# A change to a kernel

A Trainium2 kernel in Tile for eight cores. Each change is traced through the code before it is run; then its result is given, and at the end why.

## The reference

~~~python
import numpy as np
import jax
import jax.numpy as jnp
def _softmax(x, axis=-1):
    return jax.nn.softmax(x, axis=axis)
def _gelu(x):
    return jax.nn.gelu(x, approximate=True)
def _silu(x):
    return jax.nn.silu(x)
def _sigmoid(x):
    return jax.nn.sigmoid(x)
def _layernorm(x, axis=-1, eps=1e-05):
    m = jnp.mean(x, axis=axis, keepdims=True)
    v = jnp.var(x, axis=axis, keepdims=True)
    return (x - m) / jnp.sqrt(v + eps)
def _scatter_add(tgt, idx, src, axis=0):
    return tgt.at[idx].add(src)
def _segment_sum(src, seg, n):
    return jax.ops.segment_sum(src, seg, n)
kernel_name = 'mk_prb_d1_jaxref_r4_eef77a'
def setup_float32(seed: int=0):
    np.random.seed(seed)
    _w = jnp.asarray
    def _L0_attn_setup():
        import jax, jax.numpy as jnp
        import numpy as np
        B, T, D, H = (2, 512, 256, 16)
        DH = D // H
        ROPE_BASE = 10000.0
        def _rope(Xh, cos, sin):
            x0 = Xh[..., 0::2]
            x1 = Xh[..., 1::2]
            r0 = cos * x0 - sin * x1
            r1 = sin * x0 + cos * x1
            return jnp.stack((r0, r1), axis=-1).reshape(Xh.shape)
        key = jax.random.key(0)
        ks = jax.random.split(key, 5)
        s = 1.0 / np.sqrt(D)
        return {'X': jax.random.normal(ks[0], (B, T, D), dtype=jnp.float32), 'W_q': jax.random.normal(ks[1], (D, D), dtype=jnp.float32) * s, 'W_k': jax.random.normal(ks[2], (D, D), dtype=jnp.float32) * s, 'W_v': jax.random.normal(ks[3], (D, D), dtype=jnp.float32) * s, 'W_o': jax.random.normal(ks[4], (D, D), dtype=jnp.float32) * s}
    _L0_attn_in = _L0_attn_setup()
    def _L0_ffn_setup():
        import jax, jax.numpy as jnp
        import numpy as np
        FP8_E4M3_MAX = 448.0
        def fake_quant_fp8(t):
            amax = jnp.max(jnp.abs(t))
            scale = FP8_E4M3_MAX / jnp.maximum(amax, 1e-12)
            q = (t * scale).astype(jnp.float8_e4m3fn).astype(jnp.float32)
            return q / scale
        key = jax.random.key(0)
        k1, k2, k3 = jax.random.split(key, 3)
        d_in, d_out = (256, 256)
        x = jax.random.normal(k1, (4, 2048, d_in), dtype=jnp.float32)
        weight = jax.random.normal(k2, (d_out, d_in), dtype=jnp.float32) * (1.0 / np.sqrt(d_in))
        bias = jax.random.normal(k3, (d_out,), dtype=jnp.float32) * 0.01
        return {'x': x, 'weight': weight, 'bias': bias}
    _L0_ffn_in = _L0_ffn_setup()
    _d = {'L0_attn_X': _L0_attn_in['X'], 'L0_attn_W_q': _L0_attn_in['W_q'], 'L0_attn_W_k': _L0_attn_in['W_k'], 'L0_attn_W_v': _L0_attn_in['W_v'], 'L0_attn_W_o': _L0_attn_in['W_o'], 'L0_ffn_weight': _L0_ffn_in['weight'], 'L0_ffn_bias': _L0_ffn_in['bias']}
    _x0 = _d['L0_attn_X']
    _d['L0_attn_X'] = jax.random.normal(jax.random.fold_in(jax.random.key(0), 1), (8, 512, 256), dtype=_x0.dtype)
    del _x0
    return _d
def reference_float32(L0_attn_X, L0_attn_W_q, L0_attn_W_k, L0_attn_W_v, L0_attn_W_o, L0_ffn_weight, L0_ffn_bias):
    def _L0_attn_ref(X, W_q, W_k, W_v, W_o):
        import jax, jax.numpy as jnp
        import numpy as np
        B, T, D, H = (2, 512, 256, 16)
        DH = D // H
        ROPE_BASE = 10000.0
        def _rope(Xh, cos, sin):
            x0 = Xh[..., 0::2]
            x1 = Xh[..., 1::2]
            r0 = cos * x0 - sin * x1
            r1 = sin * x0 + cos * x1
            return jnp.stack((r0, r1), axis=-1).reshape(Xh.shape)
        b, t, d = X.shape
        Q = X @ W_q.T
        K = X @ W_k.T
        V = X @ W_v.T
        Qh = Q.reshape(b, t, H, DH).transpose(0, 2, 1, 3)
        Kh = K.reshape(b, t, H, DH).transpose(0, 2, 1, 3)
        Vh = V.reshape(b, t, H, DH).transpose(0, 2, 1, 3)
        theta = ROPE_BASE ** (-2.0 * jnp.arange(DH // 2, dtype=jnp.float32) / DH)
        pos = jnp.arange(t, dtype=jnp.float32)
        angles = pos[:, None] * theta[None, :]
        cos = jnp.cos(angles).astype(Qh.dtype)
        sin = jnp.sin(angles).astype(Qh.dtype)
        Qr = _rope(Qh, cos, sin)
        Kr = _rope(Kh, cos, sin)
        scores = jnp.einsum('bhqd,bhkd->bhqk', Qr, Kr) * DH ** (-0.5)
        causal = jnp.triu(jnp.ones((t, t), dtype=bool), 1)
        neg = jnp.finfo(scores.dtype).min
        scores = jnp.where(causal[None, None], neg, scores)
        pattern = jax.nn.softmax(scores, axis=-1)
        heads = jnp.einsum('bhqk,bhkd->bhqd', pattern, Vh)
        out = heads.transpose(0, 2, 1, 3).reshape(b, t, d)
        return out @ W_o.T
    def _L0_ffn_ref(x, weight, bias):
        import jax, jax.numpy as jnp
        import numpy as np
        FP8_E4M3_MAX = 448.0
        def fake_quant_fp8(t):
            amax = jnp.max(jnp.abs(t))
            scale = FP8_E4M3_MAX / jnp.maximum(amax, 1e-12)
            q = (t * scale).astype(jnp.float8_e4m3fn).astype(jnp.float32)
            return q / scale
        xq = fake_quant_fp8(x)
        wq = fake_quant_fp8(weight)
        return jnp.einsum('bsd,od->bso', xq, wq) + bias
    x = L0_attn_X
    xn = _layernorm(x, axis=-1)
    x = x + _L0_attn_ref(xn, L0_attn_W_q, L0_attn_W_k, L0_attn_W_v, L0_attn_W_o) + _L0_ffn_ref(xn, L0_ffn_weight, L0_ffn_bias)
    return x
_drawn_inputs = setup_float32
def setup_float32(seed=0):
    import zlib
    import numpy as np
    out = dict(_drawn_inputs(seed))
    spreads = {}
    factors = {'L0_ffn_bias': 8.0}
    for name, (base, spread) in spreads.items():
        noise = np.random.default_rng([zlib.crc32(name.encode()), seed]).standard_normal(out[name].shape)
        drawn = base * np.exp(spread * noise) if base else spread * noise
        out[name] = jnp.asarray(drawn.astype(out[name].dtype))
    for name, factor in factors.items():
        out[name] = (out[name] * factor).astype(out[name].dtype)
    return out
def setup_inputs():
    return {k: jnp.asarray(v).astype(jnp.bfloat16) for k, v in setup_float32(0).items()}
def reference(**inputs):
    out = reference_float32(**{k: v.astype(jnp.float32) for k, v in inputs.items()})
    return jax.tree.map(lambda v: v.astype(jnp.bfloat16), out)
~~~

## The kernel

This version passes the check below. Parts that the changes do not touch are left out, as marked.

~~~python
import ml_dtypes
import numpy as np
import concourse.bass as bass
from concourse import mybir
from concourse.libnrt import PhysicalAddress, get_dma_mask_from_physical, logical_to_physical_core_id
BF = mybir.dt.bfloat16
F32 = mybir.dt.float32
I32 = mybir.dt.int32
I16 = mybir.dt.int16
ALU = mybir.AluOpType
ACT = mybir.ActivationFunctionType
AX = mybir.AxisListType
ENG = mybir.EngineType
P = 128
# ... lines 15 to 23 stand in the diff
        "L0_attn_X": (chip, None, None),
        "L0_attn_W_v": (chip, None),
        "L0_attn_W_o": (chip, None),
        "L0_ffn_weight": (chip, None),
    }
def _constants():
    ident = np.eye(P, dtype=np.float32)
    spread = np.zeros((P, 256), np.float32)
    for h in range(8):
        for d in range(DH):
            spread[16 * h + d, 32 * h + d] = 1.0
            spread[16 * h + (d ^ 1), 32 * h + 16 + d] = 1.0
    theta = 10000.0 ** (-2.0 * np.arange(DH // 2, dtype=np.float64) / DH)
    ang = np.arange(T, dtype=np.float64)[None, :] * theta[:, None]
    cos, sin = np.cos(ang), np.sin(ang)
    table = np.zeros((P, T), np.float32)
    for h in range(4):
        for d in range(DH):
            table[32 * h + d] = cos[d // 2]
            table[32 * h + 16 + d] = sin[d // 2] * (-1.0 if d % 2 == 0 else 1.0)
    pairsum = np.zeros((P, P), np.float32)
    for r in range(P):
# ... lines 46 to 79 stand in the diff
    x_d, out_d = ins["L0_attn_X"], outs[0]
    consts_d = nc.inline_tensor(_constants(), name="kconsts")
    with (
# ... lines 83 to 86 left out
        tc.psum_pool(name="po", bufs=1) as po,
        tc.manual_schedule(engines={ENG.PE, ENG.Activation, ENG.DVE, ENG.Pool, ENG.SP}),
    ):
# ... lines 90 to 96 stand in the diff
        src = {"q": ins["L0_attn_W_q"], "k": ins["L0_attn_W_k"]}
        def load_w(eng, n):
            eng.dma_start(out=wsb[n][:], in_=src[n].rearrange("(a p) d -> p a d", p=P))
# ... lines 100 to 102 left out
                in_=x_d[0, 256 * h : 256 * h + 256, :].rearrange("(j p) d -> p j d", p=P),
            )
        load_x(0)
# ... lines 106 to 112 stand in the diff
            nc.sync.dma_start(out=wst[32 * i : 32 * i + 32, :], in_=ins[n][:, :])
# ... lines 114 to 120 stand in the diff
        ones2 = sbt([2, P], F32, "ones2")
        epst = sbt([P, 1], F32, "epst")
        st6 = sbt([P, 4, 6], F32, "st6")
# ... lines 124 to 127 left out
        xn = sbt([P, 4, D], BF, "xn")
        xn32 = sbt([P, 4, D], F32, "xn32")
        xnT = sbt([P, 2, T], BF, "xnT")
        wkT, wqT = sbt([P, 2, 512], BF, "wkT"), sbt([P, 2, 512], BF, "wqT")
        vo = sbt([P, 2, 64], BF, "vo")
        vo_all = sbt([P, 8, 2, 64], BF, "vo_all")
        wf = sbt([P, 2, 32], BF, "wf")
        wf_all = sbt([P, 8, 2, 32], BF, "wf_all")
        qk = sbt([P, 4, 2, T], BF, "qk")
        qz = sbt([P, 4, 4, T], BF, "qz")
        kd = sbt([P, 4, T], BF, "kd")
        va = sbt([P, 4, NH, 17], BF, "va")
        pts = {
            (ph, p): sbt([P, 2, 384 if ph == 2 else 512], BF, f"pt{ph}_{p}") for ph in (1, 2, 3) for p in range(8)
        }
        am = sbt([P, 2], F32, "am")
        am1 = sbt([2, 1], F32, "am1")
        amall = sbt([2, 8, 1], F32, "amall")
        amg = sbt([2, 1], F32, "amg")
# ... lines 147 to 159 stand in the diff
        ext = sbt([P, 2, 2], F32, "ext")
        safe = sbt([P, 4], F32, "safe")
        votes = sbt([1, 1], F32, "votes")
        votes_all = sbt([1, 8, 1], F32, "votes_all")
        verdict = sbt([1, 1], I32, "verdict")
        on = sbt([P, 4, NH, DH], BF, "on")
        ot = sbt([P, 4, 2, 128], BF, "ot")
        res = [sbt([P, D], BF, f"res{j}") for j in range(4)]
        gath = [sbt([P, 8, D], BF, f"gath{j}") for j in range(4)]
        gath2 = [sbt([P, 8, D], BF, f"gath2_{j}") for j in range(4)]
        bank_a = po.tile([P, 512], F32, name="bank_a")
        bank_b = po.tile([P, 512], F32, name="bank_b")
        acc = {0: bank_a, 1: bank_b, 2: bank_a, (3, 0): bank_b, (3, 1): bank_a}
        nc.vector.memset(zeros[:], 0.0)
        nc.vector.memset(qz[:, 0:2], 0.0)
# ... lines 175 to 178 left out
        nc.gpsimd.memset(wq8[:], 0.0)
        nc.gpsimd.memset(qz[:, 2:4], 0.0)
        nc.gpsimd.memset(va[:, :, :, 16:17], 1.0)
        nc.gpsimd.tensor_copy(identf[:], ident)
        ops = {}
        ps = {}
        def op(name, *args):
            def add(fn):
                ops[name] = lambda: fn(*args)
                return fn
            return add
# ... lines 190 to 195 stand in the diff
            nc.tensor.matmul(bank_a[:, 272 : 272 + n], lhsT=zeros[:, 0:128], rhs=zeros[:, 0:n], start=True, stop=True)
        def ln_ops(h):
            js = slice(2 * h, 2 * h + 2)
            both = (2 * h, 2 * h + 1)
            @op(f"bn{h}")
            def _():
                for j in both:
                    nc.vector.bn_stats(st6[:, j, :], xs[:, j, :])
                for j in both:
                    nc.vector.bn_aggr(mv[:, j, :], st6[:, j, :])
            @op(f"rs{h}")
            def _():
                nc.scalar.activation(lnv[:, js], mv[:, js, 1], ACT.Ln, bias=epst[:])
                nc.scalar.activation(rstd[:, js], lnv[:, js], ACT.Exp, scale=-0.5)
            @op(f"xa{h}")
            def _():
                for j in both:
                    if ENGINE_OF.get(f"xa{h}") == "A":
                        nc.scalar.activation(
                            xn[:, j, :], xs[:, j, :], ACT.Identity, scale=rstd[:, j : j + 1], bias=nmr[:, j : j + 1]
                        )
                    else:
                        nc.vector.tensor_scalar(
                            xn[:, j, :], xs[:, j, :], mv[:, j, 0:1], rstd[:, j : j + 1], ALU.subtract, ALU.mult
                        )
            @op(f"nm{h}")
            def _():
                nc.vector.scalar_tensor_tensor(nmr[:, js], mv[:, js, 0], -1.0, rstd[:, js], ALU.mult, ALU.mult)
            for j in both:
                @op(f"x32{j}", j)
                def _(j):
                    nc.gpsimd.tensor_scalar(
                        xn32[:, j, :], xs[:, j, :], rstd[:, j : j + 1], nmr[:, j : j + 1], ALU.mult, ALU.add
# ... lines 229 to 244 stand in the diff
                t = ps[f"w{n}"] = pst.tile([P, 2, 512], F32, name="ps", tag="st")
                for dt in range(2):
                    for fo in range(2):
                        nc.tensor.matmul(
                            t[:, dt, fo * 256 : fo * 256 + 256],
                            lhsT=wsb[n][:, fo, dt * 128 : dt * 128 + 128], rhs=spread, start=True, stop=True,
                        )
            for e, cs in ((0, slice(0, 128)), (1, slice(128, 512))):
# ... lines 253 to 269 stand in the diff
            gc = slice(g * 128, g * 128 + 128)
            s = f"{g}{h}"
            def proj(out, wt):
                for dt in range(2):
                    nc.tensor.matmul(out, lhsT=wt[:, dt, gc], rhs=xnT[:, dt, ts], start=dt == 0, stop=dt == 1)
            if (g, h) == (0, 0):
                @op("kp00")
                def _():
                    proj(m_tile("kp00", (P, 2, 256))[:, 1, :], wkT)
                @op("kc00")
                def _():
                    nc.vector.tensor_tensor(qk[:, g, 1, ts], ps["kp00"][:, 1, :], tab, ALU.mult)
                @op("qp00")
                def _():
                    proj(m_tile("qp00", (P, 2, 256))[:, 0, :], wqT)
                @op("qm00")
                def _():
                    nc.vector.tensor_tensor(qk[:, g, 0, ts], ps["qp00"][:, 0, :], tab, ALU.mult)
            else:
                @op(f"kp{s}")
                def _():
                    t = m_tile(f"kp{s}", (P, 2, 256))
                    proj(t[:, 1, :], wkT)
                    proj(t[:, 0, :], wqT)
                @op(f"kc{s}")
                def _():
                    nc.vector.tensor_tensor(
                        qk[:, g, :, ts], ps[f"kp{s}"][:], tab.unsqueeze(1).to_broadcast([P, 2, 256]), ALU.mult
                    )
            @op(f"ks{s}")
            def _():
                nc.tensor.matmul(ps[f"kp{s}"][:, 0, :], lhsT=pairsum, rhs=qk[:, g, 1, ts], start=True, stop=True)
# ... lines 302 to 305 left out
        for e, r0 in (("a", 0), ("b", 2)):
            @op(f"qz00{e}", r0, e)
            def _(r0, e):
                for r in (r0, r0 + 1):
                    spread_q(nc.scalar.copy if ENGINE_OF[f"qz00{e}"] == "A" else nc.vector.tensor_copy, slice(0, 1), 0, r)
        for h, g0, g1 in QZ_BATCHES:
            @op(f"dz{h}{g0}", h, g0, g1)
            def _(h, g0, g1):
                for r in range(4):
                    spread_q(nc.sync.dma_start, slice(g0, g1), h, r)
        def v_ops(h):
            @op(f"v{h}")
            def _():
                t = m_tile(f"v{h}", (P, 2, 256))
                for a in range(2):
                    j = 2 * h + a
                    for dt in range(2):
                        nc.tensor.matmul(
                            t[:, a, :], lhsT=xnT[:, dt, j * 128 : j * 128 + 128], rhs=vo_all[:, :, dt, 0:32],
                            start=dt == 0, stop=dt == 1,
                        )
            ops[f"ve{h}"] = lambda: evacuate(
                f"ve{h}", va[:, 2 * h : 2 * h + 2, :, 0:16], ps[f"v{h}"][:].rearrange("p a (h d) -> p a h d", h=NH)
            )
        def attention_ops(ph, pair):
# ... lines 331 to 339 stand in the diff
                for c0, i, q0, n in blocks:
                    for a, h in enumerate(heads):
                        g = h // 4
                        nc.tensor.matmul(
                            t[:, a, c0 : c0 + n],
# ... lines 345 to 350 stand in the diff
            @op(f"m{ph}{pair}")
            def _():
                if ph == 1:
                    dg = pt[:].rearrange("p a (b c) -> p a b c", b=2)[:, :, :, 0:128]
                    pat = [[0, 2], [0, 2], [1, 128]]
                else:
                    dg = pt[:, :, ph * 128 : ph * 128 + 128]
                    pat = [[0, 2], [1, 128]]
# ... lines 359 to 375 stand in the diff
            nc.vector.tensor_reduce(am[64:96, 1:2], wst[64:96, :], AX.X, ALU.max, apply_absolute_value=True)
        @op("ax")
        def _():
            nc.vector.tensor_reduce(am[:, 0:1], xn32[:], AX.XY, ALU.max, apply_absolute_value=True)
        @op("ap")
        def _():
            t = m_tile("ap")
            nc.tensor.matmul(t[0:2, 0:128], lhsT=am[:], rhs=identf[:], start=True, stop=True)
# ... lines 384 to 390 stand in the diff
            nc.vector.tensor_scalar(amd[:], identf[0:2, 0:2], amg[:], None, ALU.mult)
        @op("sc2")
        def _():
            t = m_tile("sc2")
            nc.tensor.matmul(t[:, 0:2], lhsT=ones2[:], rhs=amd[:], start=True, stop=True)
        @op("sc3")
        def _():
            nc.vector.tensor_scalar(scl[:, 0:2], ps["sc2"][:, 0:2], 1e-12, 1.0 / FP8_MAX, ALU.max, ALU.mult)
            nc.vector.reciprocal(scl[:, 2:4], scl[:, 0:2])
            pair = scl[:, 0:4].rearrange("p (a b) -> p a b", a=2)
            nc.vector.tensor_tensor(scl[:, 4:6], pair[:, :, 0], pair[:, :, 1], ALU.mult)
        xscale, wscale = scl[:, 2:3], scl[:, 3:4]
        step, per_step = scl[:, 4:5], scl[:, 5:6]
        for j in range(4):
            ops[f"xp{j}"] = lambda j=j: nc.gpsimd.tensor_tensor(xpb[:, j, :], xs[:, j, :], biasb[:], ALU.add)
        def magic(e, b):
            nc.vector.tensor_single_scalar(e.bitcast(I16), b.bitcast(I16), 0x7F80, op=ALU.bitwise_and)
            nc.vector.tensor_scalar(e, e, MIN_NORMAL, ROUND_MAGIC, ALU.max, ALU.mult)
# ... lines 409 to 423 stand in the diff
            for dt in range(2):
                nc.tensor.matmul(
                    t[:, dt * 32 : dt * 32 + 32], lhsT=wq8[:, dt * 128 : dt * 128 + 128], rhs=ident[:, 64:96],
# ... lines 427 to 433 stand in the diff
            def _():
                nc.gpsimd.tensor_scalar(xb[:, js], xn32[:, js], xscale, 1.0, ALU.mult, ALU.mult)
            @op(f"qx{i}1")
            def _():
                magic(xe[:, js], xb[:, js])
            @op(f"qx{i}2")
            def _():
                nc.vector.scalar_tensor_tensor(xu[:, js], xn32[:, js], xscale, xe[:, js], ALU.mult, ALU.add)
            @op(f"qx{i}3")
            def _():
                eng = nc.gpsimd if ENGINE_OF[f"qx{i}3"] == "G" else nc.vector
# ... lines 445 to 458 stand in the diff
            nc.vector.reciprocal(rs[:, j, hs], o[:, :, 16])
            nc.vector.scalar_tensor_tensor(
                on[:, j, hs, :], o[:, :, 0:16], per_step, rs[:, j, hs].unsqueeze(2).to_broadcast([P, n, DH]),
# ... lines 462 to 470 stand in the diff
                    out, lhsT=xqT[:, dt, j * 128 : j * 128 + 128], rhs=wf_all[:, :, dt, :], start=dt == 0, stop=False
                )
        def wo(j, f, out):
            nc.tensor.matmul(out, lhsT=ot[:, j, f, :], rhs=vo_all[:, :, f, 32:64], start=False, stop=f == 1)
        def out_ops(j):
            @op(f"n{j}")
            def _():
# ... lines 478 to 488 stand in the diff
                out = ps[f"t{j}"][:, 0, :]
                ffn(j, out)
                for f in range(2):
                    wo(j, f, out)
            @op(f"r{j}")
            def _():
                nc.vector.scalar_tensor_tensor(res[j][:], ps[f"t{j}"][:, 0, :], step, xpb[:, j, :], ALU.mult, ALU.add)
        for j in range(3):
            out_ops(j)
        @op("n3a")
        def _():
# ... lines 500 to 510 stand in the diff
            ffn(3, out)
# ... lines 512 to 519 stand in the diff
        @op("r3")
        def _():
            nc.vector.scalar_tensor_tensor(res[3][:], ps["f3"][:, 0, :], step, xpb[:, 3, :], ALU.mult, ALU.add)
        @op("flA")
        def _():
            first = rs[:].rearrange("p j h -> p (j h)")[:, 0:56]
            nc.vector.tensor_reduce(ext[:, 0, 0:1], first, AX.X, ALU.min)
            nc.vector.tensor_reduce(ext[:, 1, 0:1], first, AX.X, ALU.max)
        @op("flB")
        def _():
            last = rs[:, 3, 8:16]
            nc.vector.tensor_reduce(ext[:, 0, 1:2], last, AX.X, ALU.min)
            nc.vector.tensor_reduce(ext[:, 1, 1:2], last, AX.X, ALU.max)
            nc.vector.tensor_single_scalar(safe[:, 0:2], ext[:, 0, :], SUM_LO, op=ALU.is_ge)
            nc.vector.tensor_single_scalar(safe[:, 2:4], ext[:, 1, :], SUM_HI, op=ALU.is_le)
        @op("flP")
        def _():
# ... lines 537 to 543 stand in the diff
                nc.vector.tensor_reduce(verdict[:], votes_all[:], AX.XY, ALU.add)
        def attend_with_max(h, j, on2):
            w = 128 * (j + 1)
            q = qz[:].rearrange("p g r t -> p (g r) t")[:, bass.ds(h, 1), j * 128 : j * 128 + 128].squeeze(1)
            k = kd[:, bass.ds(h // 4, 1), 0:w].squeeze(1)
            sp = pst.tile([P, 2, 512], F32, name="ps", tag="st")
# ... lines 550 to 556 left out
            nc.vector.tensor_single_scalar(mx[:], mx[:], -0.25, op=ALU.mult)
            pb = wk.tile([P, 512], BF, name="pb")
            nc.scalar.activation(pb[:, 0:w], sc[:, 0:w], ACT.Exp, scale=0.25, bias=mx[:])
            sm = wk.tile([P, 1], F32, name="sm")
            nc.vector.tensor_reduce(sm[:], pb[:, 0:w], AX.X, ALU.add)
            nc.vector.reciprocal(sm[:], sm[:])
            tp = pm.tile([P, 512], F32, name="ps", tag="m")
            for i in range(j + 1):
                nc.tensor.matmul(
                    tp[:, i * 128 : i * 128 + 128], lhsT=pb[:, i * 128 : i * 128 + 128], rhs=ident, start=True, stop=True
                )
            pt = wk.tile([P, 512], BF, name="ptf")
            nc.vector.tensor_copy(pt[:, 0:w], tp[:, 0:w])
            o = pm.tile([P, 512], F32, name="ps", tag="m")
            for i in range(j + 1):
                v = va[:, i, bass.ds(h, 1), 0:16].squeeze(1)
                nc.tensor.matmul(o[:, 0:16], lhsT=pt[:, i * 128 : i * 128 + 128], rhs=v, start=i == 0, stop=i == j)
            nc.vector.tensor_scalar(on2[:, j, bass.ds(h, 1), :].squeeze(1), o[:, 0:16], sm[:], per_step, ALU.mult, ALU.mult)
        def redo():
            on2 = sbt([P, 4, NH, DH], BF, "on2")
# ... lines 577 to 579 left out
            for j in range(4):
                tp = pm.tile([P, 512], F32, name="ps", tag="m")
                for f in range(2):
                    nc.tensor.matmul(
                        tp[:, f * 128 : f * 128 + 128],
                        lhsT=on2[:, j, 8 * f : 8 * f + 8, :].rearrange("p h e -> p (h e)"), rhs=ident, start=True, stop=True,
                    )
                ot2 = wk.tile([P, 2, 128], BF, name="ot2")
                nc.vector.tensor_copy(ot2[:], tp[:, 0:256].rearrange("p (f q) -> p f q", f=2))
                out = pm.tile([P, 512], F32, name="ps", tag="m")
                ffn(j, out[:, 0:256])
                for f in range(2):
                    nc.tensor.matmul(
                        out[:, 0:256], lhsT=ot2[:, f, :], rhs=vo_all[:, :, f, 32:64], start=False, stop=f == 1
# ... lines 594 to 625 stand in the diff
            x_round_ops(h)
            for g in range(4):
                qk_ops(g, h)
        spread_ops("k", wkT)
        spread_ops("q", wqT)
        for ph in (1, 2, 3):
# ... lines 632 to 638 stand in the diff
                    spin(int(name[1:]))
                else:
                    ops[name]()
# ... lines 642 to 644 left out
~~~

## The check

Each version is built for the chip and then run in the instruction-level simulator with its race detector on. The run must end, and the outputs must be finite and agree with the reference within bounds. A version can fail by a data race, a semaphore race, a deadlock, NaN or inf, wrong values, a read of memory that it has not written, or a refusal by the build. The simulator fills memory that was never written with NaN and refuses most reads of bytes that still belong to an earlier tile. Tile gives a tile its slot at its first write; tiles of one tag take their slots in the order in which the code first writes them, while other ready work may be reordered; a deadlock over slots is found when the kernel is built.

## Change 1, to the kernel above

~~~diff
--- before.py
+++ after.py
@@ -15,9 +15,10 @@
 NH, DH, T, D = 16, 16, 512, 256
 LN_EPS = 1e-5
 FP8_MAX = 448.0
-ROUND_MAGIC = 1.5 * 2.0**20
+ROUND_MAGIC = 1.5 * 2.0**4
 MIN_NORMAL = 2.0**-6
 SUM_LO, SUM_HI = 1e-20, 1e20
+MASKED = -1e30
 def input_shard_spec():
     chip = ("core_a", "core_b", "hbm")
     return {
@@ -46,34 +47,36 @@
         for c in range(P):
             if r // 32 == c // 32 and r % 16 == c % 16:
                 pairsum[r, c] = 1.0
-    return np.concatenate([ident, spread, pairsum, table], axis=1).astype(ml_dtypes.bfloat16)
+    key, query = np.arange(P)[:, None], np.arange(P)[None, :]
+    mask = np.where(key > query, MASKED, 0.0)
+    return np.concatenate([ident, spread, pairsum, table, mask], axis=1).astype(ml_dtypes.bfloat16)
 def _route_to_rank0(arm):
     rank = arm.logical % 8
     p0 = logical_to_physical_core_id(arm.logical - rank, arm.node_id_4, trn_type="TRN2")
     pa = PhysicalAddress.from_phys(p0, node_id=arm.node_id_4)
     return rank, pa, get_dma_mask_from_physical(arm.pa.phys, p0)
-def _arrivals_at_rank0(arm):
+def _arrivals_at_rank0(arm, r0, r1):
     n = 0
-    for r in range(1, 8):
+    for r in range(r0, r1):
         pr = logical_to_physical_core_id(arm.logical + r, arm.node_id_4, trn_type="TRN2")
         n += bin(get_dma_mask_from_physical(pr, arm.pa.phys)).count("1")
     return n
 QZ_BATCHES = ((0, 1, 2), (0, 2, 4), (1, 0, 2), (1, 2, 4))
 ORDER = """
 *240 *240 *240 *240 *240 *240 *240 *240 *240 *240 *240 *240 *240 *240 bn0 wk rs0 nm0 wq xa0 x320 wke0 bn1 wke1
-x321 ft0 vo aw xt0 voe xp3 wqe0 rs1 kp00 qp00 wqe1 xp2 kc00 qm00 ks00 vb nm1 kd00 qz00a xp0 kp20 xa1 qz00b
-kp30 x322 kc20 s11 x323 s10 kc30 e11 ks20 xp1 ax ks30 dz02 kd20 m11 kd30 ft1 e10 kp10 xt1 m10 kc10 ap ar ks10
-dz01 kp01 bc kd10 kp11 kc01 s16 kc11 s17 e16 ks01 ks11 dz10 kd01 e17 s14 kd11 m16 v1 e14 m17 sc1 s12 ve1 sc2
-s13 m14 e12 sc3 kp21 e13 gw s15 kc21 kp31 e15 m12 qw1 s23 kc31 ks21 gx0 s33 e23 kd21 qw2 ks31 dz12 e33 qx01
-s31 kd31 v0 qx02 e31 m33 s20 ve0 gx1 fw e20 s22 qx03 m15 w10 fwe w11 e22 s21 qx11 fb m13 w12 fx0 e21 qx12 s25
-m22 w13 m20 w14 fxe0 e25 s26 m21 w15 qx13 m31 w16 e26 w17 s27 m25 n0 m23 fx1 e27 s35 m26 fxe1 t0 w20 e35 m27
-s24 te0 n1 w21 f0 e24 m35 s32 r0 t1 m24 s36 e32 te1 snd0 w22 f1 e36 m32 s30 r1 w23 w24 e30 w25 m36 w26 w27 s34
-n2 st0 snd1 s37 m30 e34 t2 w30 te2 w31 w32 e37 w33 m34 f2 n3a w34 st1 r2 w35 m37 t3a w36 flA w37 snd2 te3a n3b
-f3a flB t3b te3b f3b flP r3 flE st2 snd3 st3 flG flV
+x321 ft0 vo wqe0 xt0 rs1 voe xp3 aw kp00 wqe1 qp00 kc00 xp0 qm00 ks00 xp2 kd00 kp20 qz00b nm1 kp30 x323 kc20
+qz00a s11 x322 kc30 xa1 ks20 s10 xp1 ax kd20 ks30 dz02 vb kd30 ft1 e10 kp10 xt1 e11 m10 kc10 ap ar m11 ks10
+dz01 kp01 kd10 bc kp11 kc01 s16 kc11 s17 e16 ks01 ks11 dz10 kd01 e17 s14 kd11 m16 v0 e14 m17 s12 sc1 kp21 ve0
+m14 e12 s13 kc21 sc2 w10 m12 s15 e13 sc3 ks21 w11 e15 w12 kd21 s32 gx0 gw kp31 m13 e32 qw s21 m15 w13 kc31 w14
+e21 fw s31 gx1 qx01 dz12 ks31 fwe s23 e31 m21 kd31 v1 fb qx02 m32 w15 e23 s20 m31 ve1 w16 w17 e20 qx03 s22 m23
+n1 fx0 e22 s30 m20 fxe0 w20 n0 w21 e30 m22 s24 w22 qx11 t1 t0 e24 w23 s27 m30 te0 qx12 f0 e27 m24 s26 r0 te1
+w24 m27 s25 qx13 e26 snd0 f1 e25 s36 m26 r1 fx1 m25 e36 s33 fxe1 w25 w26 w27 e33 s34 m36 st0 n2 snd1 w30 w31
+e34 s35 m33 t2 w32 e35 te2 w33 m34 s37 n3a f2 m35 st1 flA e370 w34 r2 w35 e371 w36 w370 t3a snd2 n3b *240 w371
+te3a f3a n3c flB t3b te3b f3b flP r3 st2 flE snd3 st3 flG flV
 """.split()
 ENGINE_OF = dict(item.split(":") for item in """
-xt0:A xa1:A xt1:V wke0:A wke1:A wqe0:V wqe1:A voe:V kd00:A kd01:V kd10:A kd11:V kd20:A kd21:V kd30:A kd31:V
-qz00a:V qz00b:V ve0:V ve1:V te0:V te1:V te2:V te3a:V te3b:A qx03:V qx13:V fwe:A fxe0:V fxe1:V
+xt0:V xa1:A xt1:V wke0:A wke1:A wqe0:A wqe1:A voe:V kd00:V kd01:V kd10:A kd11:V kd20:A kd21:V kd30:A kd31:V
+qz00a:A qz00b:A ve0:V ve1:V te0:V te1:A te2:V te3a:A te3b:A qx03:V qx13:V fwe:A fxe0:V fxe1:V
 """.split())
 def kernel(tc, ins, outs):
     nc = tc.nc
@@ -90,7 +93,7 @@
         def sbt(shape, dtype, name):
             return sb.tile(shape, dtype, name=name)
         xs = sbt([P, 4, D], BF, "xs")
-        cst = sbt([P, 1024], BF, "cst")
+        cst = sbt([P, 1152], BF, "cst")
         wsb = {n: sbt([P, 2, D], BF, f"w_{n}") for n in ("q", "k")}
         wst = sbt([P, D], BF, "wst")
         biasb = sbt([P, D], BF, "biasb")
@@ -106,7 +109,7 @@
         nc.scalar.dma_start(out=cst[:, 0:384], in_=consts_d[:, 0:384])
         load_w(nc.sync, "k")
         load_w(nc.scalar, "q")
-        nc.sync.dma_start(out=cst[:, 384:1024], in_=consts_d[:, 384:1024])
+        nc.sync.dma_start(out=cst[:, 384:1152], in_=consts_d[:, 384:1152])
         load_x(1)
         nc.gpsimd.memset(wst[96:128, :], 0.0)
         for i, n in enumerate(("L0_attn_W_v", "L0_attn_W_o", "L0_ffn_weight")):
@@ -114,7 +117,7 @@
         nc.sync.dma_start(out=biasb[:], in_=ins["L0_ffn_bias"][:].unsqueeze(0).to_broadcast([P, D]))
         nc.scalar.preload_act_table_set("natural_log_exp_and_others")
         ident, spread = cst[:, 0:128], cst[:, 128:384]
-        pairsum, table = cst[:, 384:512], cst[:, 512:1024]
+        pairsum, table, mask = cst[:, 384:512], cst[:, 512:1024], cst[:, 1024:1152]
         zeros = sbt([P, 240], BF, "zeros")
         ones = sbt([P, 1], F32, "ones")
         identf = sbt([P, P], F32, "identf")
@@ -147,13 +150,13 @@
         amd = sbt([2, 2], F32, "amd")
         scl = sbt([P, 6], F32, "scl")
         xpb = sbt([P, 4, D], F32, "xpb")
-        w32 = sbt([P, D], F32, "w32")
+        wu = sbt([P, D], BF, "wu")
         wb = sbt([P, D], BF, "wb")
         we = sbt([P, D], BF, "we")
         wq8 = sbt([P, D], BF, "wq8")
         xb = sbt([P, 4, D], BF, "xb")
         xe = sbt([P, 4, D], BF, "xe")
-        xu = sbt([P, 4, D], F32, "xu")
+        xu = sbt([P, 4, D], BF, "xu")
         xq8 = sbt([P, 4, D], BF, "xq8")
         xqT = sbt([P, 2, T], BF, "xqT")
         rs = sbt([P, 4, NH], F32, "rs")
@@ -190,6 +193,8 @@
         def m_tile(name, shape=(P, 512)):
             ps[name] = pm.tile(list(shape), F32, name="ps", tag="m")
             return ps[name]
+        def flat_bf(name):
+            return ps[name][:].bitcast(BF).rearrange("p a b -> p (a b)")
         def evacuate(name, out, in_):
             (nc.scalar.copy if ENGINE_OF[name] == "A" else nc.vector.tensor_copy)(out, in_)
         def spin(n):
@@ -229,16 +234,19 @@
                     )
             @op(f"ft{h}")
             def _():
-                t = m_tile(f"ft{h}", (P, 2, 256))
+                m_tile(f"ft{h}", (P, 2, 256))
                 for a in range(2):
                     for dt in range(2):
-                        nc.tensor.matmul(
-                            t[:, dt, a * 128 : a * 128 + 128],
-                            lhsT=xn[:, 2 * h + a, dt * 128 : dt * 128 + 128], rhs=ident, start=True, stop=True,
+                        c0 = dt * 256 + a * 128
+                        nc.tensor.transpose(
+                            flat_bf(f"ft{h}")[:, c0 : c0 + 128], xn[:, 2 * h + a, dt * 128 : dt * 128 + 128], ident
                         )
             @op(f"xt{h}")
             def _():
-                evacuate(f"xt{h}", xnT[:, :, 256 * h : 256 * h + 256], ps[f"ft{h}"][:])
+                evacuate(
+                    f"xt{h}", xnT[:, :, 256 * h : 256 * h + 256],
+                    flat_bf(f"ft{h}")[:, 0:512].rearrange("p (a b) -> p a b", a=2),
+                )
         def spread_ops(n, wt):
             @op(f"w{n}")
             def _():
@@ -253,17 +261,16 @@
                 ops[f"w{n}e{e}"] = lambda e=e, cs=cs: evacuate(f"w{n}e{e}", wt[:, :, cs], ps[f"w{n}"][:, :, cs])
         @op("vo")
         def _():
-            t = m_tile("vo")
+            m_tile("vo", (P, 2, 256))
             for dt in range(2):
-                nc.tensor.matmul(
-                    t[:, dt * 64 : dt * 64 + 64], lhsT=wst[:, dt * 128 : dt * 128 + 128], rhs=ident[:, 0:64],
-                    start=True, stop=True,
+                nc.tensor.transpose(
+                    flat_bf("vo")[:, dt * 64 : dt * 64 + 64], wst[:, dt * 128 : dt * 128 + 128], ident[:, 0:64]
                 )
-        ops["voe"] = lambda: evacuate("voe", vo[:], ps["vo"][:, 0:128].rearrange("p (a b) -> p a b", a=2))
+        ops["voe"] = lambda: evacuate("voe", vo[:], flat_bf("vo")[:, 0:128].rearrange("p (a b) -> p a b", a=2))
         def gather(sem, every, mine, pattern):
             inc = cc.remote_dma_broadcast_einops(every, mine, remote_sem=cc.sems[sem], repeat=pattern)
             cc.wait_inc(cc.sems[sem], inc, acquire=[every])
-        ops["vb"] = lambda: gather(5, vo_all[:], vo[:], "R p a f -> S p R a f")
+        ops["vb"] = lambda: gather(6, vo_all[:], vo[:], "R p a f -> S p R a f")
         def qk_ops(g, h):
             ts = slice(256 * h, 256 * h + 256)
             tab = table[:, ts]
@@ -331,9 +338,20 @@
             w = 512 if ph == 3 else 384
             pt = pts[ph, pair]
             heads = (2 * pair, 2 * pair + 1)
+            last = (ph, pair) == (3, 7)
             @op(f"s{ph}{pair}")
             def _():
                 t = ps[ph, pair] = pst.tile([P, 2, 512], F32, name="ps", tag="st")
+                if last:
+                    for a, h in enumerate(heads):
+                        for i in range(4):
+                            out = t[:, a, i * 128 : i * 128 + 128]
+                            nc.tensor.matmul(
+                                out, lhsT=kd[:, 3, i * 128 : i * 128 + 128], rhs=qz[:, 3, h % 4, 384:512],
+                                start=True, stop=i < 3,
+                            )
+                        nc.tensor.matmul(out, lhsT=ident, rhs=mask, start=False, stop=True)
+                    return
                 blocks = ((0, 0, 0, 256), (256, 1, 128, 128)) if ph == 1 else tuple(
                     (i * 128, i, ph * 128, 128) for i in range(ph + 1)
                 )
@@ -345,6 +363,25 @@
                             lhsT=kd[:, g, i * 128 : i * 128 + 128], rhs=qz[:, g, h % 4, q0 : q0 + n],
                             start=True, stop=True,
                         )
+            def weigh(a):
+                h = heads[a]
+                if ph == 1:
+                    todo = ((0, 0, 0), (1, 128, 0), (1, 256, 1))
+                else:
+                    todo = tuple((ph, i * 128, i) for i in range(ph + 1))
+                for j, c0, i in todo:
+                    out = acc[3, pair // 4] if j == 3 else acc[j]
+                    nc.tensor.matmul(
+                        out[:, h * 17 : h * 17 + 17], lhsT=pt[:, a, c0 : c0 + 128], rhs=va[:, i, h, :],
+                        start=i == 0, stop=i == j,
+                    )
+            if last:
+                for a in range(2):
+                    @op(f"e{ph}{pair}{a}", a)
+                    def _(a):
+                        nc.scalar.activation(pt[:, a, :], ps[ph, pair][:, a, :], ACT.Exp, scale=0.25)
+                    ops[f"w{ph}{pair}{a}"] = lambda a=a: weigh(a)
+                return
             @op(f"e{ph}{pair}")
             def _():
                 nc.scalar.activation(pt[:, :, 0:w], ps[ph, pair][:, :, 0:w], ACT.Exp, scale=0.25)
@@ -359,17 +396,8 @@
                 nc.gpsimd.affine_select(dg, dg, pat, ALU.is_ge, 0.0, base=0, channel_multiplier=-1)
             @op(f"w{ph}{pair}")
             def _():
-                for a, h in enumerate(heads):
-                    if ph == 1:
-                        todo = ((0, 0, 0), (1, 128, 0), (1, 256, 1))
-                    else:
-                        todo = tuple((ph, i * 128, i) for i in range(ph + 1))
-                    for j, c0, i in todo:
-                        out = acc[3, pair // 4] if j == 3 else acc[j]
-                        nc.tensor.matmul(
-                            out[:, h * 17 : h * 17 + 17], lhsT=pt[:, a, c0 : c0 + 128], rhs=va[:, i, h, :],
-                            start=i == 0, stop=i == j,
-                        )
+                for a in range(2):
+                    weigh(a)
         cstate = {}
         @op("aw")
         def _():
@@ -384,7 +412,7 @@
         @op("ar")
         def _():
             nc.vector.tensor_reduce(am1[:], ps["ap"][0:2, 0:128], AX.X, ALU.max)
-        ops["bc"] = lambda: gather(4, amall[:], am1[:], "R p f -> S p R f")
+        ops["bc"] = lambda: gather(5, amall[:], am1[:], "R p f -> S p R f")
         @op("sc1")
         def _():
             nc.vector.tensor_reduce(amg[:], amall[:], AX.XY, ALU.max)
@@ -409,15 +437,12 @@
         fr = slice(64, 96)
         @op("gw")
         def _():
-            nc.gpsimd.tensor_scalar(wb[fr], wst[fr], scl[fr, 3:4], 1.0, ALU.mult, ALU.mult)
-            nc.gpsimd.tensor_scalar(w32[fr], wst[fr], scl[fr, 3:4], 1.0, ALU.mult, ALU.mult)
-        @op("qw1")
-        def _():
+            nc.vector.tensor_scalar(wb[fr], wst[fr], scl[fr, 3:4], None, ALU.mult)
             magic(we[fr], wb[fr])
-        @op("qw2")
-        def _():
-            nc.gpsimd.tensor_tensor(w32[fr], w32[fr], we[fr], ALU.add)
-            nc.gpsimd.tensor_tensor(wq8[fr], w32[fr], we[fr], ALU.subtract)
+        @op("qw")
+        def _():
+            nc.vector.scalar_tensor_tensor(wu[fr], wst[fr], scl[fr, 3:4], we[fr], ALU.mult, ALU.add)
+            nc.vector.tensor_tensor(wq8[fr], wu[fr], we[fr], ALU.subtract)
         @op("fw")
         def _():
             t = m_tile("fw")
@@ -427,7 +452,7 @@
                     start=True, stop=True,
                 )
         ops["fwe"] = lambda: evacuate("fwe", wf[:], ps["fw"][:, 0:64].rearrange("p (a b) -> p a b", a=2))
-        ops["fb"] = lambda: gather(6, wf_all[:], wf[:], "R p a f -> S p R a f")
+        ops["fb"] = lambda: gather(7, wf_all[:], wf[:], "R p a f -> S p R a f")
         def x_round_ops(i):
             js = slice(2 * i, 2 * i + 2)
             @op(f"gx{i}")
@@ -445,14 +470,17 @@
                 eng.tensor_tensor(xq8[:, js], xu[:, js], xe[:, js], ALU.subtract)
             @op(f"fx{i}")
             def _():
-                t = m_tile(f"fx{i}", (P, 2, 256))
+                m_tile(f"fx{i}", (P, 2, 256))
                 for dt in range(2):
                     for a in range(2):
-                        nc.tensor.matmul(
-                            t[:, dt, a * 128 : a * 128 + 128],
-                            lhsT=xq8[:, 2 * i + a, dt * 128 : dt * 128 + 128], rhs=ident, start=True, stop=True,
-                        )
-            ops[f"fxe{i}"] = lambda: evacuate(f"fxe{i}", xqT[:, :, 256 * i : 256 * i + 256], ps[f"fx{i}"][:])
+                        c0 = dt * 256 + a * 128
+                        nc.tensor.transpose(
+                            flat_bf(f"fx{i}")[:, c0 : c0 + 128], xq8[:, 2 * i + a, dt * 128 : dt * 128 + 128], ident
+                        )
+            ops[f"fxe{i}"] = lambda: evacuate(
+                f"fxe{i}", xqT[:, :, 256 * i : 256 * i + 256],
+                flat_bf(f"fx{i}")[:, 0:512].rearrange("p (a b) -> p a b", a=2),
+            )
         def normalise(j, hs, a):
             n = hs.stop - hs.start
             o = a[:, hs.start * 17 : hs.stop * 17].rearrange("p (h e) -> p h e", e=17)
@@ -462,9 +490,7 @@
                 ALU.mult, ALU.mult,
             )
         def flip_o(j, f, out):
-            nc.tensor.matmul(
-                out, lhsT=on[:, j, 8 * f : 8 * f + 8, :].rearrange("p h e -> p (h e)"), rhs=ident, start=True, stop=True
-            )
+            nc.tensor.transpose(out, on[:, j, 8 * f : 8 * f + 8, :].rearrange("p h e -> p (h e)"), ident)
         def ffn(j, out):
             for dt in range(2):
                 nc.tensor.matmul(
@@ -478,11 +504,11 @@
                 normalise(j, slice(0, 16), acc[j])
             @op(f"t{j}")
             def _():
-                t = m_tile(f"t{j}", (P, 2, 256))
+                m_tile(f"t{j}", (P, 2, 256))
                 for f in range(2):
-                    flip_o(j, f, t[:, 1, f * 128 : f * 128 + 128])
+                    flip_o(j, f, flat_bf(f"t{j}")[:, 512 + f * 128 : 512 + f * 128 + 128])
             ops[f"te{j}"] = lambda: evacuate(
-                f"te{j}", ot[:, j], ps[f"t{j}"][:, 1, :].rearrange("p (f q) -> p f q", f=2)
+                f"te{j}", ot[:, j], flat_bf(f"t{j}")[:, 512:768].rearrange("p (f q) -> p f q", f=2)
             )
             @op(f"f{j}")
             def _():
@@ -500,11 +526,15 @@
             normalise(3, slice(0, 8), acc[3, 0])
         @op("n3b")
         def _():
-            normalise(3, slice(8, 16), acc[3, 1])
+            normalise(3, slice(8, 14), acc[3, 1])
+        @op("n3c")
+        def _():
+            normalise(3, slice(14, 16), acc[3, 1])
         @op("t3a")
         def _():
-            flip_o(3, 0, m_tile("t3a")[:, 0:128])
-        ops["te3a"] = lambda: evacuate("te3a", ot[:, 3, 0], ps["t3a"][:, 0:128])
+            m_tile("t3a", (P, 2, 256))
+            flip_o(3, 0, flat_bf("t3a")[:, 0:128])
+        ops["te3a"] = lambda: evacuate("te3a", ot[:, 3, 0], flat_bf("t3a")[:, 0:128])
         @op("f3a")
         def _():
             out = m_tile("f3", (P, 2, 256))[:, 0, :]
@@ -512,8 +542,9 @@
             wo(3, 0, out)
         @op("t3b")
         def _():
-            flip_o(3, 1, m_tile("t3b")[:, 0:128])
-        ops["te3b"] = lambda: evacuate("te3b", ot[:, 3, 1], ps["t3b"][:, 0:128])
+            m_tile("t3b", (P, 2, 256))
+            flip_o(3, 1, flat_bf("t3b")[:, 0:128])
+        ops["te3b"] = lambda: evacuate("te3b", ot[:, 3, 1], flat_bf("t3b")[:, 0:128])
         @op("f3b")
         def _():
             wo(3, 1, ps["f3"][:, 0, :])
@@ -537,7 +568,7 @@
             t = m_tile("flP")
             nc.tensor.matmul(t[0:1, 0:4], lhsT=ones[:], rhs=safe[:], start=True, stop=True)
         ops["flE"] = lambda: nc.vector.tensor_reduce(votes[:], ps["flP"][0:1, 0:4], AX.X, ALU.add)
-        ops["flG"] = lambda: gather(7, votes_all[:], votes[:], "R p f -> S p R f")
+        ops["flG"] = lambda: gather(8, votes_all[:], votes[:], "R p f -> S p R f")
         @op("flV")
         def _():
             with nc.allow_low_precision(reason="a count of at most 4096"):
@@ -594,32 +625,36 @@
                     )
                 res[j] = sbt([P, D], BF, f"res2_{j}")
                 nc.vector.scalar_tensor_tensor(res[j][:], out[:, 0:256], step, xpb[:, j, :], ALU.mult, ALU.add)
-            for j in range(4):
-                send(j, gath2, 8)
-            for j in range(4):
-                collect(j, gath2, 8, nc.gpsimd)
-        def send(j, gath, sem0):
+            send(range(4), gath2, lambda r: 9)
+            collect(range(4), gath2, lambda r: 9, ((1, 8),), nc.gpsimd)
+        def send(js, gath, sem):
             for arm in tc.SwitchCoreId([ENG.Pool], n=256):
                 rank, pa, mask = _route_to_rank0(arm)
                 if rank != 0:
-                    cc.remote_dma(
-                        gath[j][:, rank, :], res[j][:], remote_sem=cc.sems[sem0 + j],
-                        pid=pa.pnc, routing_id=pa.rid, dma_engine_mask=mask,
-                    )
-        def collect(j, gath, sem0, eng):
+                    for j in js:
+                        cc.remote_dma(
+                            gath[j][:, rank, :], res[j][:], remote_sem=cc.sems[sem(rank)],
+                            pid=pa.pnc, routing_id=pa.rid, dma_engine_mask=mask,
+                        )
+        def collect(js, gath, sem, groups, eng):
             for arm in tc.SwitchCoreId(list({ENG.Pool, eng.engine}), n=256):
-                rank, pa, mask = _route_to_rank0(arm)
-                if rank == 0:
-                    eng.dma_start(out=out_d[0, 128 * j : 128 * j + 128, :], in_=res[j][:])
-                    cc.wait_entry_barrier(synchronizes=[gath[j][:]])
-                    cc.wait_inc(cc.sems[sem0 + j], _arrivals_at_rank0(arm), acquire=[gath[j][:]])
-                    eng.dma_start(
-                        out=out_d[1:8, 128 * j : 128 * j + 128, :].rearrange("b p d -> p b d"),
-                        in_=gath[j][:, 1:8, :],
-                    )
-        for j in range(4):
-            ops[f"snd{j}"] = lambda j=j: send(j, gath, 0)
-            ops[f"st{j}"] = lambda j=j: collect(j, gath, 0, nc.sync)
+                if arm.logical % 8 == 0:
+                    for j in js:
+                        eng.dma_start(out=out_d[0, 128 * j : 128 * j + 128, :], in_=res[j][:])
+                    for r0, r1 in groups:
+                        got = [gath[j][:, r0:r1, :] for j in js]
+                        cc.wait_entry_barrier(synchronizes=got)
+                        cc.wait_inc(cc.sems[sem(r0)], len(js) * _arrivals_at_rank0(arm, r0, r1), acquire=got)
+                        for j in js:
+                            eng.dma_start(
+                                out=out_d[r0:r1, 128 * j : 128 * j + 128, :].rearrange("b p d -> p b d"),
+                                in_=gath[j][:, r0:r1, :],
+                            )
+        for j in range(3):
+            ops[f"snd{j}"] = lambda j=j: send((j,), gath, lambda r: j)
+            ops[f"st{j}"] = lambda j=j: collect((j,), gath, lambda r: j, ((1, 8),), nc.sync)
+        ops["snd3"] = lambda: send((3,), gath, lambda r: 3 + r // 4)
+        ops["st3"] = lambda: collect((3,), gath, lambda r: 3 + r // 4, ((1, 4), (4, 8)), nc.sync)
         for h in range(2):
             ln_ops(h)
             v_ops(h)
@@ -632,7 +667,7 @@
             for pair in range(8):
                 attention_ops(ph, pair)
         with tc.collective(
-            replica_groups=[list(range(8))], shared_outs=[t[:] for t in (amall, vo_all, wf_all, votes_all, *gath, *gath2)], sems=12
+            replica_groups=[list(range(8))], shared_outs=[t[:] for t in (amall, vo_all, wf_all, votes_all, *gath, *gath2)], sems=10
         ) as cc:
             for name in ORDER:
                 if name[0] == "*":
~~~

### Trace

**1. The hunks in order.**
- Constants: `ROUND_MAGIC` becomes 24, and `MASKED` is new. `cst` grows from 1024 to 1152 columns, with `mask` at 1024:1152.
- `_arrivals_at_rank0` takes a rank range.
- `ORDER` and `ENGINE_OF` are rewritten.
- `w32` (F32) becomes `wu` (BF), and `xu` becomes BF.
- `flat_bf` is new. `ft`, `vo`, `fx`, `t`, `t3a` and `t3b` become `nc.tensor.transpose` into bf16 views of `m` tiles.
- Gather semaphores move to 5, 6, 7 and 8. Output semaphores are 0 to 4, the redo uses 9, and `sems=10`.
- `s37` gains a mask matmul. `e37` and `w37` split into `e370`, `e371`, `w370` and `w371`, and `m37` is gone.
- `gw`, `qw1` and `qw2` become `gw` and `qw` on VectorE.
- `n3b` splits into `n3b` (heads 8 to 13) and `n3c` (heads 14 and 15).
- `send` and `collect` take lists and groups.

**2. Rounding.** Does 24 suit a bf16 sum? With |x| in [2^E, 2^(E+1)), the addend is 24·2^E. The sum lies in [22, 26]·2^E, where bf16's spacing is 2^(4-7)·2^E = 2^-3·2^E, which is e4m3's step. Formerly 1.5·2^20 in fp32 gave 2^(20-23), the same step. For the largest scaled value near 448, E is 8 and 24·256 is representable. Subtracting `xe` recovers the rounded value. VectorE computes internally in fp32, as the Trainium skill's VectorE page states, so the narrowing happens at the write. This is sound.

**3. Transposes.** An `m` tile of (P, 2, 256) F32 is 2048 bytes, so `flat_bf` has 1024 bf16 columns. `ft` writes columns 0:512, and `xt` reads 0:512 as two runs of 256, in the same `dt*256 + a*128` layout. `t{j}` writes 512:768, which is bytes 1024 to 1535. `f{j}` writes F32 columns 0:256, which is bytes 0 to 1023, so the two are disjoint. The Trainium skill's PSUM page warns that 2-byte transposes write words in pairs. Every run here is 64 or 128 elements, unit step and word aligned, so each element lands at its own address. The dtypes of output and input agree. `vo` passes `ident[:, 0:64]`, giving out = in.T @ ident[:, 0:64], shape [128, 64]. The arithmetic fits; whether the builder wants a square identity is not shown.

**4. Slots of tag `m`.** The pool sizes are left out, so live tiles are counted. After `kp10`, `ap` and `ar`, `kp01` comes before `kd10`: `ap` is already free and `kp10` is live, so two are live. Then `kd10` precedes `kp11`. In the middle, `v0 … kp21 ve0 … sc2 … sc3 … kd21 … kp31 … fw … fwe … kd31 v1 … ve1 fx0 … fxe0 t1 t0` never exceeds two. At the end, `f3` with `t3b`, then `te3b` before `flP`, is two again. For `st`, `s12` follows `e14`, and `s13 s15` is a live pair drained by `e13 e15`. No more than two are live there either.

**5. The masked last block.** For i = 3, `start=True, stop=False` writes columns 384:512 and sets their bits. The mask matmul with `start=False` then adds to them. Earlier blocks of the same bank lose only bits, not data. ident.T @ mask is indexed [key, query], with -1e30 where key > query. Exp of -2.5e29 is 0. `m37` is therefore not needed.

**6. Semaphores.** `snd3` uses 3 + r // 4: ranks 1 to 3 use 3, and ranks 4 to 7 use 4. `collect` waits on the groups (1, 4) and (4, 8) with matching arrival counts. In `lambda j=j: send((j,), gath, lambda r: j)` the inner `j` is the outer lambda's own parameter. In the redo, every sender raises 9 four times, and the wait is `len(js)` = 4 times the arrivals. Indices 0 to 9 fit `sems=10`.

**7. New order, producers first.** `s11` (heads 2 and 3) follows `qz00b`, and `s10` follows `qz00a`. `w10` follows `m10` and `ve0`; `w20` follows `ve1` and `m20`. `f2` follows `fxe1`, and `f0` follows `fb`. Each read has its writer ahead of it.

**8. New order, accumulator banks.** Does each bank keep its result until it is normalised? The unchanged line is `acc = {0: bank_a, 1: bank_b, 2: bank_a, (3, 0): bank_b, (3, 1): bank_a}`. Phase 1 fills `bank_a` (block 0) and `bank_b` (block 1). Phase 2 writes j = 2, again `bank_a`. So `n0` must come before the first `w2x`, and `n1` before the first `w3x`. The old order had `n0` well before `w20`. The new text reads `n1 fx0 e22 s30 m20 fxe0 w20 n0 w21`.

**9. What `w20` does there.** For pair 0, `weigh(0)` writes `out[:, 0:17]` and `weigh(1)` writes `out[:, 17:34]` of `bank_a`. Each runs i = 0, 1, 2 with `start=i == 0`, so the first matmul overwrites block 0's sums. The following `n0` runs `normalise(0, slice(0, 16), acc[0])`. It reads columns 0:272, of which 0:34 now hold the attention of queries 256 to 383. Tile tracks accesses in traced order, so `n0` waits for `w20`; there is no race and no NaN. `w21` then waits for `n0`.

**10. Does anything restore it?** `on[:, 0, 0:2, :]` goes through `t0`, `te0`, `f0`, `r0` and `snd0` with no later rewrite. The redo depends on row sums leaving 1e-20 to 1e20; block 2's sums are ordinary, so on ordinary data it does not replace the result. Tokens 0 to 127 of every batch therefore carry heads 0 and 1 of tokens 256 to 383. Token 0 should get V of itself but gets an average over some 257 keys. Through 32 of the 256 columns of W_o, the error there is about sqrt(32)/16, roughly 0.35 in scale, falling for later tokens.

**11. The other bank swaps.** `n1` precedes `w30`. `n2` precedes `w34` and follows `w27`. `n3b` reads columns 136:238, `*240` writes 272:512, and `w371` writes 255:272 before `n3c`. These hold, so step 8 stands alone.

**12. Weighing.** The certain fault is `w20` ahead of `n0` on a shared bank. It is met on every schedule and is finite. The square-identity question is only an unknown of the build. The forecast is wrong values in the first 128 tokens, with some doubt over how tight the bound is.

Verdict before the run: it gives wrong values (chance of passing: 6 in 100).

### Result

The version gave wrong values.

~~~text
AssertionError: relative error 3.672814e-02 > 2e-2
assert 0.03672813539436382 < 0.02
~~~

## Trying a fix

Steps 8 to 10 found this fault. The relative error 0.0367 against the bound 0.02 fits heads 0 and 1 of tokens 0 to 127 being replaced through `w20` before `n0` on `bank_a`. The repair puts `n0` before `w20` in `ORDER`.

~~~diff
--- before.py
+++ after.py
@@ -70,5 +70,5 @@
 m14 e12 s13 kc21 sc2 w10 m12 s15 e13 sc3 ks21 w11 e15 w12 kd21 s32 gx0 gw kp31 m13 e32 qw s21 m15 w13 kc31 w14
 e21 fw s31 gx1 qx01 dz12 ks31 fwe s23 e31 m21 kd31 v1 fb qx02 m32 w15 e23 s20 m31 ve1 w16 w17 e20 qx03 s22 m23
-n1 fx0 e22 s30 m20 fxe0 w20 n0 w21 e30 m22 s24 w22 qx11 t1 t0 e24 w23 s27 m30 te0 qx12 f0 e27 m24 s26 r0 te1
+n1 fx0 e22 s30 m20 fxe0 n0 w20 w21 e30 m22 s24 w22 qx11 t1 t0 e24 w23 s27 m30 te0 qx12 f0 e27 m24 s26 r0 te1
 w24 m27 s25 qx13 e26 snd0 f1 e25 s36 m26 r1 fx1 m25 e36 s33 fxe1 w25 w26 w27 e33 s34 m36 st0 n2 snd1 w30 w31
 e34 s35 m33 t2 w32 e35 te2 w33 m34 s37 n3a f2 m35 st1 flA e370 w34 r2 w35 e371 w36 w370 t3a snd2 n3b *240 w371
~~~

All eight `w1` operations precede `n0`, so it now reads complete sums before `w20` overwrites them. The other bank reuses already have their normalisations first. VectorE's order is unchanged and TensorE only waits at `w20` for `n0`, which needs nothing later, so no deadlock follows. No tile or semaphore count moves. The message fits one finite, local fault; a smaller second error hidden under it is the remaining risk. Chance of passing: 94 in 100.

The patched version passed the check.

The run confirms that the order of `n0` and `w20` was the fault: that swap alone brings the outputs within bounds. It does not measure what error remains, and the patched version was not run on a chip. The patch cures the fault and keeps the whole change otherwise. It gives up only letting `w20` go ahead of `n0`. Placing `n0` earlier, anywhere after `w17`, would also do.

## Why change 1 failed

The deciding rule is in the code: where `acc` gives one bank to two query blocks, the old block's result must be read before the new block's first write to the same columns. Before the change, `ORDER` kept it with `n0` ahead of `w20`. Dependency tracking keeps the traced order, so it could not restore this. A chip would be harmed as well (not run): the Trainium skill's PSUM page says a `first_mm` matmul overwrites.

The trace in hindsight. The forecast was right. Steps 8 and 9 decided it and hold: the shared bank, then the order of its last read and its next write. Step 4 rested on pool sizes that are left out, and step 3 left open whether the builder wants a square identity. The run reached the comparison of outputs, so the build accepted the slots and the `ident[:, 0:64]` transpose. Step 12's doubt about how tight the bound is was settled by the same run. The trace named no second fault, and the patched version passed with nothing else altered.

To carry over. When a hand-written order is changed over PSUM banks that serve several accumulators in turn, list for each bank the last read of the old result and the first write of the new one to the same columns, and compare their positions. Dependency tracking keeps the order written, even when that order is wrong.
